# A change to a kernel

A Trainium2 kernel in raw Bass. Each change is traced through the code before it is run; then its result is given, and at the end why.

## The inputs

From the reference program:

~~~python
kernel_name = 'mk_audio_tower_d1_tok_audfeat1024_r4_31e672'
~~~

The reference program's inputs, by name, type and shape:

~~~text
x: float32 [32, 375, 80]
L0_tok_W1: float32 [640, 256]
L0_tok_b1: float32 [256]
L0_tok_W2: float32 [256, 256]
L0_tok_b2: float32 [256]
L0_tok_gamma: float32 [256]
L0_tok_beta: float32 [256]
L0_attn_kernel: float32 [3, 16, 256, 64]
L0_attn_WO: float32 [1, 1024, 256]
L0_ffn_shared_up: float32 [1, 256, 1024]
L0_ffn_shared_down: float32 [1, 1024, 256]
L0_ffn_routed_up: float32 [8, 256, 1024]
L0_ffn_routed_down: float32 [8, 1024, 256]
L0_ffn_router_w: float32 [256, 8]
~~~

## The kernel

This version passes the check below. Parts that the changes do not touch are left out, as marked.

~~~python
from contextlib import ExitStack
import concourse.bass as bass
from concourse import mybir
ALU = mybir.AluOpType
ACT = mybir.ActivationFunctionType
F32 = mybir.dt.float32
F32R = mybir.dt.float32r
I32 = mybir.dt.int32
U32 = mybir.dt.uint32
AX = mybir.AxisListType.X
P = 128
EPS = 1e-5
HI, LO = 0, 1
PASSES = ((HI, HI), (HI, LO), (LO, HI))
class Chain:
    def __init__(self, eng, sem, start=0):
        self.eng, self.sem, self.start, self.n = eng, sem, start, 0
    def then(self, ins):
        self.n += 1
        ins.then_inc(self.sem, 1)
        self.eng.wait_ge(self.sem, self.start + self.n)
def audio_tower_kernel(nc, x, W1, b1, W2, b2, gamma, beta, qkv_w, WO, sh_up, sh_down, rt_up, rt_down, router_w, out):
    B, L, D = x.shape
    STRIDE, FRAMES = 4, 8
    KF = STRIDE * D
    SL = 1 + (L + STRIDE - (L - FRAMES) % STRIDE - FRAMES) // STRIDE
    FG = SL + 1
    TP = 96
    GPITCH = TP + 2
    HD = W2.shape[1]
    MC = HD // P
    GB = 4
    NG = B // GB
    N = GB * TP
    NT = B * TP
    _, H, _, DH = qkv_w.shape
    NJ = H // 2
    SCALE = 1.0 / (DH * DH * H)
    F = sh_up.shape[2]
    FC = F // P
    E = rt_up.shape[0]
    ET = 256
    MAXT = -(-B * SL // ET)
    CAP = MAXT * ET
    KC = (112, 112, 96)
    KO = (0, 112, 224)
    ln_out = nc.dram_tensor("ln_out", (NG, P, 2, MC * N), F32).ap()
    slots = nc.dram_tensor("slots", (E * CAP, HD), F32).ap()
    base = nc.dram_tensor("base", (NG, TP, GB * HD), F32).ap()
    with ExitStack() as ctx:
        def sb(c, name, shape, dt=F32):
            return c.enter_context(nc.sbuf_tensor(name, shape, dt))
        def ps(c, name, shape, dt=F32):
            return c.enter_context(nc.psum_tensor(name, shape, dt))
        def sem(c, name):
            return c.enter_context(nc.semaphore(name))
# ... lines 57 to 66 left out
        top_p = sb(ctx, "top_p", [TP, B, 2])
        slot = sb(ctx, "slot", [TP, 2, B], U32)
# ... lines 69 to 314 left out
        small = [TP, GB, E]
        ex = sb(ctx, "ex", small)
        tops = sb(ctx, "tops", small)
        top_i = sb(ctx, "top_i", small, U32)
        idx = sb(ctx, "idx", [TP, GB, 2])
        mask = sb(ctx, "mask", [TP, 2, GB, E])
        both = sb(ctx, "both", small)
        rank = sb(ctx, "rank", small)
        pick = sb(ctx, "pick", [TP, 2, GB, E])
        slot_f = sb(ctx, "slot_f", [TP, 2, GB])
        slot_now = sb(ctx, "slot_now", [TP, 2, GB], U32)
        row_mx = sb(ctx, "row_mx", [TP, GB])
        row_sum = sb(ctx, "row_sum", [TP, GB])
        next_row = sb(ctx, "next_row", [TP, E])
        numbers = sb(ctx, "numbers", [TP, E])
        before_w = sb(ctx, "before_w", [SL, TP])
        ones_w = sb(ctx, "ones_w", [SL, TP])
        pj_ps = ps(ctx, "pj_ps", [P, 2, 512])
# ... lines 333 to 335 left out
        filled = [sem(ctx, "filled_act"), sem(ctx, "filled_dve")]
        taken = [sem(ctx, "taken_act"), sem(ctx, "taken_dve")]
        h_added = sem(ctx, "h_added")
        affine = sem(ctx, "affine")
        ln = [{k: sem(ctx, "ln%d_%s" % (i + 1, k)) for k in
               ("sq", "log", "root", "square", "scaled", "halved", "rstd", "out", "hi", "lo")} for i in range(2)]
        stored = sem(ctx, "stored")
        kept = sem(ctx, "kept")
        logits_shifted = sem(ctx, "logits_shifted")
        logits_exp = sem(ctx, "logits_exp")
        masks_done = sem(ctx, "masks_done")
        slots_set = sem(ctx, "slots_set")
        scattered = sem(ctx, "scattered")
        cleared = sem(ctx, "cleared")
        probs_there = sem(ctx, "probs_there")
        sending = sem(ctx, "sending")
        r_chain = sem(ctx, "r_chain")
        sh_hi = sem(ctx, "sh_hi")
# ... lines 354 to 356 left out
        with ExitStack() as c:
            NU = 2 * NJ
            VW = 2 * P
# ... lines 360 to 394 left out
            def tiles(kind):
                ahead, behind = kind != "last", kind != "first"
                t = ["q1", "k1", "v00", "v01", "v02", "v03"] + ["mean1"] * ahead + ["q2", "k2", "v10", "v11", "q3", "k3"]
                t += ["var1"] * ahead + ["v12", "v13"] + ["mean2"] * behind + ["q4", "k4"] + ["var2"] * behind
                t += ["v20", "v21", "q5", "k5", "v22", "v23", "q6", "k6"] + ["router", "xt0", "xt1"] * behind
                t += ["q7", "k7", "v30", "v31"] + ["logits"] * behind + ["v32", "v33"]
                t += ["rank"] * behind + ["q0", "k0"] * ahead
                return t
            def bank_of(tile):
                if tile[0] == "v" and tile[1].isdigit():
                    return int(tile[2]) % 2
                return 1 if tile[0] == "k" or tile in ("mean1", "mean2", "router", "logits", "rank") else 0
            SERIES = {"start": ["mean1", "var1", "q0", "k0"], "drain": ["mean2", "var2", "router", "xt0", "xt1", "logits", "rank"]}
            SERIES.update({kind: tiles(kind) for kind in ("first", "middle", "last")})
            def number(g, tile, back=0):
                bank = bank_of(tile)
                series = {kind: [t for t in ts if bank_of(t) == bank] for kind, ts in SERIES.items()}
                size = {kind: len(ts) for kind, ts in series.items()}
                before = size["start"] + size["first"]
                if not isinstance(g, int):
                    return (g - 1) * size["middle"] + (before + series["middle"].index(tile) + 1 - back * size["middle"])
                g -= back
                if g < 0:
                    return series["start"].index(tile) + 1
                if g == 0:
                    return size["start"] + series["first"].index(tile) + 1
                if g < NG - 1:
                    return before + (g - 1) * size["middle"] + series["middle"].index(tile) + 1
                before += (NG - 2) * size["middle"]
                if g == NG - 1:
                    return before + series["last"].index(tile) + 1
                return before + size["last"] + series["drain"].index(tile) + 1
            def ge(eng, s, value):
                if not (isinstance(value, int) and value <= 0):
                    eng.wait_ge(s, value)
            def begin(pe, g, tile):
                ge(pe, taken[bank_of(tile)], number(g, tile) - 1)
            def mean_tile(pe, g, i, n):
                tile = "mean%d" % (i + 1)
                pe.wait_ge(*((affine, n + 1) if i == 0 else (h_added, n + 1)))
                begin(pe, g, tile)
                for m in range(MC):
                    ins = pe.matmul(pj_ps[:, 1, 0:N], mean_w[:, :], hT[:, m, gcols(n)], start=(m == 0), stop=(m == 1))
                ins.then_inc(filled[1], 1)
            def var_tile(pe, g, i, n):
                tile = "var%d" % (i + 1)
                pe.wait_ge(ln[i]["sq"], n + 1)
                begin(pe, g, tile)
                for m in range(MC):
                    ins = pe.matmul(pj_ps[:, 0, 0:N], mean_w[:, :], sq[i][:, m, :], start=(m == 0), stop=(m == 1))
                ins.then_inc(filled[0], 1)
            def router_tile(pe, g, n):
                pe.wait_ge(ln[1]["out"], n + 1)
                begin(pe, g, "router")
                for m in range(MC):
                    ins = pe.matmul(pj_ps[:, 1, 0:N], rw[:, m, :], dev[1][:, m, :], start=(m == 0), stop=(m == 1))
                ins.then_inc(filled[1], 1)
            def rows_tile(pe, g, r, n):
                begin(pe, g, "xt%d" % r)
                for q in range(2):
                    for m in range(MC):
                        b = 2 * r + q
                        ins = pe.transpose(pj_ps[0:TP, 0, q * HD + m * P:q * HD + (m + 1) * P],
                                           dev[1][:, m, b * TP:(b + 1) * TP], ident[:, :])
                ins.then_inc(filled[0], 1)
            def logits_tile(pe, g, n):
                pe.wait_ge(taken[1], number(g, "router"))
                begin(pe, g, "logits")
                for b in range(GB):
                    ins = pe.transpose(pj_ps[0:TP, 1, b * P:(b + 1) * P], lgT[:, b * TP:(b + 1) * TP], ident[:, :])
                ins.then_inc(filled[1], 1)
            def rank_tile(pe, g, n):
                pe.wait_ge(masks_done, n + 1)
                begin(pe, g, "rank")
                pe.matmul(pj_ps[0:TP, 1, 0:GB * E], before_w[:, :], both[0:SL, :, :].rearrange("p b e -> p (b e)"),
                          start=True, stop=False)
                for k in range(1, GB):
                    pe.matmul(pj_ps[0:TP, 1, k * E:GB * E], ones_w[:, :],
                              both[0:SL, 0:GB - k, :].rearrange("p b e -> p (b e)"), start=False, stop=(k == GB - 1))
                for b in range(GB):
                    ins = pe.matmul(pj_ps[0:TP, 1, GB * E:(GB + 1) * E], ones_w[:, :], both[0:SL, b, :],
                                    start=(b == 0), stop=(b == GB - 1))
                ins.then_inc(filled[1], 1)
            def square(act, g, i, n):
                act.wait_ge(taken[1], number(g, "mean%d" % (i + 1)))
                ge(act, ln[i]["rstd"], n)
                act.activation(sq[i][:, :, :], dev[i][:, :, :], ACT.Square).then_inc(ln[i]["sq"], 1)
            def root(act, g, i, n):
                act.wait_ge(filled[0], number(g, "var%d" % (i + 1)))
                ge(act, ln[i]["scaled"], n)
                act.activation(var[i][:, :], pj_ps[:, 0, 0:N], ACT.Identity, bias=eps_c[:, :]).then_inc(taken[0], 1)
                act.wait_ge(taken[0], number(g, "var%d" % (i + 1)))
                ge(act, ln[i]["out"], n)
                act.activation(rstd[i][:, :], var[i][:, :], ACT.Ln).then_inc(ln[i]["log"], 1)
                act.wait_ge(ln[i]["log"], n + 1)
                act.activation(rstd[i][:, :], rstd[i][:, :], ACT.Exp, scale=-0.5).then_inc(ln[i]["root"], 1)
            def halve(act, i, n):
                act.wait_ge(ln[i]["scaled"], n + 1)
                t = sq[i][:, 0, :]
                act.activation(t, t, ACT.Identity, bias=half3_c[:, :], scale=-0.5).then_inc(ln[i]["halved"], 1)
            def hi(act, g, i, n):
                act.wait_ge(ln[i]["out"], n + 1)
                if i == 0:
                    for b in range(2):
                        if not (isinstance(g, int) and g < 0):
                            act.wait_ge(filled[b], number(g, "v3%d" % (2 + b)))
                    act.activation(xg[:, HI, :, :], dev[0][:, :, :], ACT.Copy).then_inc(ln[0]["hi"], 1)
                else:
                    ge(act, stored, n * 16)
                    act.activation(split2[:, HI, :, :], dev[1][:, :, :], ACT.Copy).then_inc(ln[1]["hi"], 1)
            def take_rows(act, g, r, n):
                act.wait_ge(filled[0], number(g, "xt%d" % r))
                if r == 0:
                    ge(act, scattered, n * (2 * GB * 16))
                act.activation(x_rows[:, 2 * r:2 * r + 2, :], pj_ps[0:TP, 0, :].rearrange("p (b n) -> p b n", b=2),
                               ACT.Copy).then_inc(taken[0], 1)
            def exp_logits(act, n):
                act.wait_ge(logits_shifted, n + 1)
                act.activation(ex[:, :, :], ex[:, :, :], ACT.Exp).then_inc(logits_exp, 1)
            def deviation(dve, g, i, n):
                dve.wait_ge(filled[1], number(g, "mean%d" % (i + 1)))
                ge(dve, ln[i]["lo"], n)
                if i == 1:
                    ge(dve, kept, n)
                    if not (isinstance(n, int) and n == 0):
                        dve.wait_ge(filled[0], number(g, "xt1", back=1))
                for m in range(MC):
                    ins = dve.tensor_tensor(dev[i][:, m, :], hT[:, m, gcols(n)], pj_ps[:, 1, 0:N], ALU.subtract)
                ins.then_inc(taken[1], 1)
            def normalise(dve, i, n):
                dve.wait_ge(ln[i]["rstd"], n + 1)
                for m in range(MC):
                    ins = dve.tensor_tensor(dev[i][:, m, :], dev[i][:, m, :], rstd[i][:, :], ALU.mult)
                ins.then_inc(ln[i]["out"], 1)
            def lo(dve, i, n):
                dve.wait_ge(ln[i]["hi"], n + 1)
                to = (xg, split2)[i]
                dve.tensor_tensor(to[:, LO, :, :], dev[i][:, :, :], to[:, HI, :, :], ALU.subtract
                                  ).then_inc(ln[i]["lo"], 1)
            def take_router(dve, g):
                dve.wait_ge(filled[1], number(g, "router"))
                dve.tensor_copy(lgT[:, :], pj_ps[:, 1, 0:N]).then_inc(taken[1], 1)
            R_STEPS = 11
            wide = lambda a: a.unsqueeze(2).broadcast_to(small)
            def route_shift(dve, g, n):
                ch = Chain(dve, r_chain, n * R_STEPS)
                dve.wait_ge(filled[1], number(g, "logits"))
                lg = pj_ps[0:TP, 1, :].rearrange("p (b e) -> p b e", b=GB)[:, :, 0:E]
                dve.tensor_copy(ex[:, :, :], lg).then_inc(taken[1], 1)
                dve.wait_ge(taken[1], number(g, "logits"))
                ch.then(dve.tensor_reduce(row_mx[:, :], ex[:, :, :], AX, ALU.max))
                dve.tensor_tensor(ex[:, :, :], ex[:, :, :], wide(row_mx[:, :]), ALU.subtract).then_inc(logits_shifted, 1)
            def route_top(dve, n):
                ch = Chain(dve, r_chain, n * R_STEPS + 1)
                dve.wait_ge(logits_exp, n + 1)
                ch.then(dve.tensor_reduce(row_sum[:, :], ex[:, :, :], AX, ALU.add))
                ch.then(dve.reciprocal(row_sum[:, :], row_sum[:, :]))
                ch.then(dve.tensor_tensor(ex[:, :, :], ex[:, :, :], wide(row_sum[:, :]), ALU.mult))
                dve.sem_inc(probs_there, 1)
                for b in range(GB):
                    ins = dve.max(out=tops[:, b, :], in_=ex[:, b, :])
                ch.then(ins)
            def route_masks(dve, n):
                ch = Chain(dve, r_chain, n * R_STEPS + 5)
                dve.tensor_copy(top_p[:, bass.ds(n * GB, GB), :], tops[:, :, 0:2])
                for b in range(GB):
                    ins = dve.max_index(out=top_i[:, b, :], in_max=tops[:, b, :], in_values=ex[:, b, :])
                ch.then(ins)
                ch.then(dve.tensor_copy(idx[:, :, :], top_i[:, :, 0:2]))
                every = numbers[:, :].unsqueeze(1).broadcast_to(small)
                for k in range(2):
                    ins = dve.tensor_tensor(mask[:, k, :, :], idx[:, :, k:k + 1].broadcast_to(small), every, ALU.is_equal)
                ch.then(ins)
                dve.tensor_tensor(both[:, :, :], mask[:, 0, :, :], mask[:, 1, :, :], ALU.add).then_inc(masks_done, 1)
            def route_slots(dve, g, n):
                ch = Chain(dve, r_chain, n * R_STEPS + 8)
                dve.wait_ge(filled[1], number(g, "rank"))
                at = pj_ps[0:TP, 1, 0:GB * E].rearrange("p (b e) -> p b e", e=E)
                ch.then(dve.tensor_tensor(rank[:, :, :], at, next_row[:, :].unsqueeze(1).broadcast_to(small), ALU.add))
                dve.tensor_tensor(next_row[:, :], next_row[:, :], pj_ps[0:TP, 1, GB * E:(GB + 1) * E], ALU.add
                                  ).then_inc(taken[1], 1)
                for k in range(2):
                    ins = dve.tensor_tensor(pick[:, k, :, :], mask[:, k, :, :], rank[:, :, :], ALU.mult)
                ch.then(ins)
                ch.then(dve.tensor_reduce(slot_f[:, :, :], pick[:, :, :, :], AX, ALU.add))
                ge(dve, scattered, n * (2 * GB * 16))
                dve.tensor_copy(slot[:, :, bass.ds(n * GB, GB)], slot_f[:, :, :])
                dve.tensor_copy(slot_now[:, :, :], slot_f[:, :, :]).then_inc(slots_set, 1)
            def newton(pool, i, n, step):
                t = sq[i][:, 0, :]
                if step == 0:
                    pool.wait_ge(ln[i]["root"], n + 1)
                    pool.tensor_tensor(t, rstd[i][:, :], rstd[i][:, :], ALU.mult).then_inc(ln[i]["square"], 1)
                    pool.wait_ge(ln[i]["square"], n + 1)
                    pool.tensor_tensor(t, t, var[i][:, :], ALU.mult).then_inc(ln[i]["scaled"], 1)
                else:
                    pool.wait_ge(ln[i]["halved"], n + 1)
                    pool.tensor_tensor(rstd[i][:, :], rstd[i][:, :], t, ALU.mult).then_inc(ln[i]["rstd"], 1)
            def keep(pool, n):
                pool.wait_ge(ln[1]["out"], n + 1)
                pool.tensor_tensor(hT[:, :, gcols(n)], hT[:, :, gcols(n)], dev[1][:, :, :], ALU.add).then_inc(kept, 1)
            def scatter(pool, n, i, rows_at):
                if i == 0:
                    pool.wait_ge(slots_set, n + 1)
                    pool.wait_ge(taken[0], rows_at)
                    pool.wait_ge(cleared, E * 16)
                    pool.sem_inc(sending, 1)
                b, k = divmod(i, 2)
                pool.indirect_dma_start(
                    out=slots, out_offset=bass.IndirectOffsetOnAxis(ap=slot_now[0:SL, k, b:b + 1], axis=0),
                    in_=x_rows[0:SL, b, :], in_offset=None).then_inc(scattered, 16)
# ... lines 606 to 631 left out
            def _(pe):
                def v_tile(g, tile):
                    jj, b = int(tile[1]), int(tile[2])
                    begin(pe, g, tile)
                    k = 0
                    for m in range(MC):
                        for dp, wp in PASSES:
                            at = m * 1024 + jj * VW
                            ins = pe.matmul(pj_ps[0:TP, b % 2, 0:VW], xg[:, dp, m, b * TP:(b + 1) * TP],
                                            wB[:, wp, at:at + VW], start=(k == 0), stop=(k == 5))
                            k += 1
                    ins.then_inc(filled[b % 2], 1)
                def qk_tile(g, tile):
                    t, j = (0, 1)[tile[0] == "k"], int(tile[1])
                    begin(pe, g, tile)
                    k = 0
                    for m in range(MC):
                        for wp, dp in PASSES:
                            at = m * 2048 + t * 1024 + j * P
                            ins = pe.matmul(pj_ps[:, t, 0:N], wA[:, wp, at:at + P], xg[:, dp, m, :],
                                            start=(k == 0), stop=(k == 5))
                            k += 1
                    ins.then_inc(filled[t], 1)
# ... lines 655 to 693 left out
                                            start=(j == 0 and k == 0), stop=(j == NJ - 1 and k == 2))
                    ins.then_inc(wo_done, 1)
                def group(g, behind, ahead):
                    V = {0: "00 01", 1: "02 03", 3: "10 11", 5: "12 13", 7: "20 21", 9: "22 23", 12: "30 31", 13: "32 33"}
                    for s in range(NU):
                        scores(g, s)
                        if s % 2 == 0 and s // 2 + 1 < NJ:
                            qk_tile(g, "q%d" % (s // 2 + 1))
                            qk_tile(g, "k%d" % (s // 2 + 1))
                        if s == NU - 1 and behind:
                            rank_tile(pe, g, g - 1)
                        if s == NU - 1 and ahead:
                            pe.wait_ge(ln[0]["lo"], g + 2)
                            qk_tile(g, "q0")
                            qk_tile(g, "k0")
                        for v in V.get(s, "").split():
                            v_tile(g, "v" + v)
                        for lag, what in ((2, turn), (3, values)):
                            if s >= lag:
                                what(g, s - lag)
                            elif behind:
                                what(g - 1, NU + s - lag)
                        if s % 2 and s >= 5:
                            output(g, (s - 5) // 2)
                        elif s in (1, 3) and behind:
                            output(g - 1, NJ - 2 + s // 2)
                        if s == 1 and ahead:
                            mean_tile(pe, g, 0, g + 1)
                        if s == 4 and ahead:
                            var_tile(pe, g, 0, g + 1)
                        if behind:
                            if s == 5:
                                mean_tile(pe, g, 1, g - 1)
                            if s == 6:
                                var_tile(pe, g, 1, g - 1)
                            if s == 11:
                                router_tile(pe, g, g - 1)
                                rows_tile(pe, g, 0, g - 1)
                                rows_tile(pe, g, 1, g - 1)
                            if s == 12:
                                logits_tile(pe, g, g - 1)
                def start():
                    pe.wait_ge(rw_in, 16)
                    pe.wait_ge(tri_set, 2)
                    mean_tile(pe, -1, 0, 0)
                    var_tile(pe, -1, 0, 0)
                    pe.wait_ge(ln[0]["lo"], 1)
                    qk_tile(-1, "q0")
                    qk_tile(-1, "k0")
# ... lines 743 to 753 left out
            def _(act):
                def take(g, tile):
                    act.wait_ge(filled[0], number(g, tile))
# ... lines 757 to 786 left out
                        ins = act.activation(oT[rows, j % 2, HI, 2 * half:2 * half + 2, :], o4[rows, :, h, :], ACT.Copy)
                    ins.then_inc(o_hi, 1)
                def group(g, behind, ahead):
                    V = {0: "00", 1: "02", 3: "10", 5: "12", 7: "20", 9: "22", 12: "30", 13: "32"}
                    for s in range(NU):
                        if s == 6 and behind:
                            square(act, g, 1, g - 1)
                        if s == 7 and behind:
                            root(act, g, 1, g - 1)
                        if s % 2 == 0 and s // 2 + 1 < NJ:
                            take_q(g, s // 2 + 1, g)
                        if s == NU - 1 and ahead:
                            take_q(g, 0, g + 1)
                        if s in V:
                            take_v(g, "v" + V[s])
                        if s >= 2:
                            take_turned(g, s - 2)
                        elif behind:
                            take_turned(g - 1, NU + s - 2)
                        exps(g, s)
                        if s >= 3:
                            take_o(g, s - 3)
                        elif behind:
                            take_o(g - 1, NU + s - 3)
                        if ahead:
                            if s == 0:
                                normalise_batch(g + 1)
                            if s == 2:
                                square(act, g, 0, g + 1)
                            if s == 4:
                                root(act, g, 0, g + 1)
                            if s == 6:
                                halve(act, 0, g + 1)
                            if s == 14:
                                hi(act, g, 0, g + 1)
                        if behind:
                            if s == 8:
                                halve(act, 1, g - 1)
                            if s == 11:
                                hi(act, g, 1, g - 1)
                                take_rows(act, g, 0, g - 1)
                                take_rows(act, g, 1, g - 1)
                            if s == 13:
                                exp_logits(act, g - 1)
                        if not ahead and s >= 13:
                            shared_hi(s - 13)
                def shared_hi(q):
                    act.wait_ge(filled[1], number(NG - 1, "k7"))
                    act.wait_ge(raw2_in, 32)
                    cols = slice(q * 1024, (q + 1) * 1024)
                    act.activation(wA[:, HI, cols], raw2[:, cols], ACT.Copy).then_inc(sh_hi, 1)
                def start():
                    normalise_batch(0)
                    square(act, -1, 0, 0)
                    root(act, -1, 0, 0)
                    halve(act, 0, 0)
                    hi(act, -1, 0, 0)
                    act.wait_ge(ring_zero, 4)
                    take_q(-1, 0, 0)
# ... lines 846 to 855 left out
            def _(dve):
                def take(g, tile):
                    dve.wait_ge(filled[1], number(g, tile))
                def take_k(g, j, n):
                    take(g, "k%d" % j)
                    ge(dve, scores_done, n * NU + 2 * (j - 1))
                    for h in range(2):
                        rows = slice(h * DH, (h + 1) * DH)
                        ins = dve.tensor_copy(kB[rows, j % 2, :, h, :],
                                              pj_ps[rows, 1, 0:N].rearrange("p (b t) -> p b t", b=GB))
                    ins.then_inc(taken[1], 1)
# ... lines 867 to 871 left out
                def add(n):
                    dve.wait_ge(wo_done, n * NJ + NJ)
                    for m in range(MC):
                        ins = dve.tensor_tensor(hT[:, m, gcols(n)], hT[:, m, gcols(n)], y_ps[:, m, 0:N], ALU.add)
                    ins.then_inc(h_added, 1)
                def shift(g, u):
                    dve.wait_ge(scores_done, g * NU + (u + 1))
                    s4 = s_ps[:, u % 2, 0:4 * TP].rearrange("p (i t) -> p i t", i=4)[:, :, 0:SL]
                    dve.tensor_reduce(mx[:, u % 2, :], s4, AX, ALU.max).then_inc(max_done, 1)
                    ge(dve, turned, g * NU + (u - 3))
                    dve.wait_ge(max_done, g * NU + (u + 1))
                    dve.tensor_tensor(prob[:, u % 4, :, 0:SL], s4, mx[:, u % 2, :].unsqueeze(2).broadcast_to([TP, 4, SL]),
                                      ALU.subtract).then_inc(shifted, 1)
                def total(g, u):
                    dve.wait_ge(exp_done, g * NU + (u + 1))
                    ge(dve, scaled, g * NU + (u - 1))
                    dve.tensor_reduce(sm[:, u % 2, :], prob[:, u % 4, :, 0:SL], AX, ALU.add).then_inc(sum_done, 1)
                    dve.wait_ge(sum_done, g * NU + (u + 1))
                    dve.reciprocal(rc[:, u % 2, :], sm[:, u % 2, :]).then_inc(recip_done, 1)
                def take_o(g, u):
                    j, half = divmod(u, 2)
# ... lines 893 to 897 left out
                        ins = dve.tensor_tensor(oT[rows, j % 2, LO, clips, :], o4[rows, :, h, :],
                                                oT[rows, j % 2, HI, clips, :], ALU.subtract)
                    ins.then_inc(o_lo, 1)
                def group(g, behind, ahead):
                    V = {0: "01", 1: "03", 3: "11", 5: "13", 7: "21", 9: "23", 12: "31", 13: "33"}
                    for s in range(NU):
                        shift(g, s)
                        if s % 2 == 0 and s // 2 + 1 < NJ:
                            take_k(g, s // 2 + 1, g)
                        if s >= 1:
                            total(g, s - 1)
                        elif behind:
                            total(g - 1, NU - 1)
                        if s == NU - 1 and behind:
                            route_slots(dve, g, g - 1)
                        if s == NU - 1 and ahead:
                            take_k(g, 0, g + 1)
                        if s in V:
                            take_v(g, "v" + V[s])
                        if s >= 3:
                            take_o(g, s - 3)
                        elif behind:
                            take_o(g - 1, NU + s - 3)
                        if s == 3 and behind:
                            add(g - 1)
                        if ahead:
                            if s == 1:
                                deviation(dve, g, 0, g + 1)
                            if s == 9:
                                normalise(dve, 0, g + 1)
                            if s == 14:
                                lo(dve, 0, g + 1)
                        if behind:
                            if s == 5:
                                deviation(dve, g, 1, g - 1)
                            if s == 10:
                                normalise(dve, 1, g - 1)
                            if s == 11:
                                lo(dve, 1, g - 1)
                                take_router(dve, g)
                            if s == 12:
                                route_shift(dve, g, g - 1)
                            if s == 13:
                                route_top(dve, g - 1)
                            if s == 14:
                                route_masks(dve, g - 1)
                        if not ahead and s >= 14:
                            shared_lo(s - 14)
                def shared_lo(q):
                    dve.wait_ge(sh_hi, q + 1)
                    cols = slice(q * 1024, (q + 1) * 1024)
                    dve.tensor_tensor(wA[:, LO, cols], raw2[:, cols], wA[:, HI, cols], ALU.subtract)
# ... lines 950 to 971 left out
            def _(pool):
                def group(g, behind, ahead, scattering=True):
                    for u in range(NU):
                        pool.wait_ge(recip_done, g * NU + (u + 1))
                        p = prob[:, u % 4, :, 0:SL]
                        pool.tensor_tensor(p, p, rc[:, u % 2, :].unsqueeze(2).broadcast_to([TP, 4, SL]), ALU.mult
                                           ).then_inc(scaled, 1)
                        if ahead:
                            if u == 4:
                                newton(pool, 0, g + 1, 0)
                            if u == 7:
                                newton(pool, 0, g + 1, 1)
                        if behind:
                            if u == 6:
                                newton(pool, 1, g - 1, 0)
                            if u == 8:
                                newton(pool, 1, g - 1, 1)
                            if u == 11:
                                keep(pool, g - 1)
                        if scattering and u < 2 * GB:
                            scatter(pool, g - 2, u, number(g, "xt1", back=1))
                def start():
# ... lines 994 to 996 left out
                    pool.memset(zeros[:, :], 0.0).then_inc(ring_zero, 1)
                    pool.memset(before_w[:, :], 1.0).then_inc(ones_set, 1)
                    pool.memset(ones_w[:, :], 1.0).then_inc(tri_set, 1)
                    pool.wait_ge(ones_set, 1)
                    pool.affine_select(out=before_w[:, :], in_=before_w[:, :], compare_op=ALU.is_gt, fill=0.0, base=0,
# ... lines 1002 to 1013 left out
        with ExitStack() as c:
            G1 = 3
            YR = 8
# ... lines 1017 to 1070 left out
            LN, LG = NG - 1, NG
# ... lines 1072 to 1349 left out
                def w0_part(q):
                    cols = slice(q * 1024, (q + 1) * 1024)
                    act.activation(wB[:, HI, cols], raw[:, cols], ACT.Copy).then_inc(w0_hi, 1)
# ... lines 1353 to 1398 left out
            def _(dve):
                def split(g, f):
                    dve.wait_ge(gelu_done, g * FC + (f + 1))
                    dve.tensor_copy(act_s[:, HI, f, :], act_f[:, f % 2, :]).then_inc(act_hi, 1)
                    dve.wait_ge(act_hi, g * FC + (f + 1))
                    dve.tensor_tensor(act_s[:, LO, f, :], act_f[:, f % 2, :], act_s[:, HI, f, :], ALU.subtract
                                      ).then_inc(act_lo, 1)
                def add(g):
                    dve.wait_ge(dn_done, g + 1)
                    dve.wait_ge(bt_done, g * 2)
                    for m in range(MC):
                        ins = dve.tensor_tensor(bg[:, m, :], hT[:, m, gcols(g)], dn_ps[:, m, 0:N], ALU.add)
                    ins.then_inc(summed, 1)
# ... lines 1412 to 1427 left out
                def w0_part(q):
                    cols = slice(q * 1024, (q + 1) * 1024)
                    dve.wait_ge(w0_hi, q + 1)
                    dve.tensor_tensor(wB[:, LO, cols], raw[:, cols], wB[:, HI, cols], ALU.subtract).then_inc(w0_lo, 1)
                def splits(g, fs=range(FC)):
                    for f in fs:
                        split(g, f)
# ... lines 1435 to 1456 left out
                splits(0, range(6, FC))
                take_router(dve, LG)
                add(0)
                route_shift(dve, LG, LN)
                route_top(dve, LN)
                splits(1, range(0, 2))
                route_masks(dve, LN)
                splits(1, range(2, 4))
                route_slots(dve, LG, LN)
                splits(1, range(4, FC))
                add(1)
                w0_part(0)
# ... lines 1469 to 1508 left out
_INS = ["x", "L0_tok_W1", "L0_tok_b1", "L0_tok_W2", "L0_tok_b2", "L0_tok_gamma", "L0_tok_beta", "L0_attn_kernel",
        "L0_attn_WO", "L0_ffn_shared_up", "L0_ffn_shared_down", "L0_ffn_routed_up", "L0_ffn_routed_down",
        "L0_ffn_router_w"]
def kernel(**inputs):
# ... lines 1513 to 1517 left out
    for name in _INS:
        a = np.ascontiguousarray(inputs[name])
        arrays[f"in_{name}"] = a
        args.append(nc.dram_tensor(f"in_{name}", a.shape, mybir.dt.from_np(a.dtype), kind="ExternalInput").ap())
    shape = (inputs["x"].shape[0], 93, inputs["L0_tok_W2"].shape[1])
    args.append(nc.dram_tensor("out_0", shape, F32, kind="ExternalOutput").ap())
# ... lines 1524 to 1527 left out
~~~

## The check

Each version is built for the chip and then run in the instruction-level simulator with its race detector on. The run must end, and the outputs must be finite and agree with the reference within bounds. A version can fail by a data race, a semaphore race, a deadlock, NaN or inf, wrong values, a read of memory that it has not written, or a refusal by the build. The simulator fills memory that was never written with NaN and refuses most reads of bytes that still belong to an earlier tile. The race detector takes semaphore waits and drains, with what follows from them, as order. Queue order serves between TensorE's matmuls and transposes, except in the row-tile case below; on another engine it does not order a compute instruction's write after an earlier compute instruction's read, whatever the distance. It also counts as data races, when nothing orders them, two engines on one PSUM bank and 32-partition quadrant, reads included; two matmuls from different row tiles of one tiling mode into one bank and quadrant; and two Pool instructions in which different Q7 cores both read or both write the same 16 partitions, the cores being counted from each operand's start partition. A wait on an engine's compute instruction covers its earlier compute instructions. Most reads of SBUF or PSUM bytes last written under another tensor's name are refused, padding included.

## Change 1, to the kernel above

~~~diff
--- before.py
+++ after.py
@@ -347,6 +347,7 @@
         slots_set = sem(ctx, "slots_set")
         scattered = sem(ctx, "scattered")
         cleared = sem(ctx, "cleared")
+        slots_known = sem(ctx, "slots_known")
         probs_there = sem(ctx, "probs_there")
         sending = sem(ctx, "sending")
         r_chain = sem(ctx, "r_chain")
@@ -397,7 +398,7 @@
                 t = ["q1", "k1", "v00", "v01", "v02", "v03"] + ["mean1"] * ahead + ["q2", "k2", "v10", "v11", "q3", "k3"]
                 t += ["var1"] * ahead + ["v12", "v13"] + ["mean2"] * behind + ["q4", "k4"] + ["var2"] * behind
                 t += ["v20", "v21", "q5", "k5", "v22", "v23", "q6", "k6"] + ["router", "xt0", "xt1"] * behind
-                t += ["q7", "k7", "v30", "v31"] + ["logits"] * behind + ["v32", "v33"]
+                t += ["v30", "v31"] + ["logits"] * behind + ["q7", "k7", "v32", "v33"]
                 t += ["rank"] * behind + ["q0", "k0"] * ahead
                 return t
             def bank_of(tile):
@@ -466,13 +467,14 @@
             def rank_tile(pe, g, n):
                 pe.wait_ge(masks_done, n + 1)
                 begin(pe, g, "rank")
-                pe.matmul(pj_ps[0:TP, 1, 0:GB * E], before_w[:, :], both[0:SL, :, :].rearrange("p b e -> p (b e)"),
+                to = pj_ps[0:TP, 1, 0:(GB + 1) * E]
+                pe.matmul(to[:, 0:GB * E], before_w[:, :], both[0:SL, :, :].rearrange("p b e -> p (b e)"),
                           start=True, stop=False)
                 for k in range(1, GB):
-                    pe.matmul(pj_ps[0:TP, 1, k * E:GB * E], ones_w[:, :],
+                    pe.matmul(to[:, k * E:GB * E], ones_w[:, :],
                               both[0:SL, 0:GB - k, :].rearrange("p b e -> p (b e)"), start=False, stop=(k == GB - 1))
                 for b in range(GB):
-                    ins = pe.matmul(pj_ps[0:TP, 1, GB * E:(GB + 1) * E], ones_w[:, :], both[0:SL, b, :],
+                    ins = pe.matmul(to[:, GB * E:(GB + 1) * E], ones_w[:, :], both[0:SL, b, :],
                                     start=(b == 0), stop=(b == GB - 1))
                 ins.then_inc(filled[1], 1)
             def square(act, g, i, n):
@@ -534,52 +536,71 @@
             def take_router(dve, g):
                 dve.wait_ge(filled[1], number(g, "router"))
                 dve.tensor_copy(lgT[:, :], pj_ps[:, 1, 0:N]).then_inc(taken[1], 1)
-            R_STEPS = 11
+            R_STEPS = 10
             wide = lambda a: a.unsqueeze(2).broadcast_to(small)
-            def route_shift(dve, g, n):
-                ch = Chain(dve, r_chain, n * R_STEPS)
+            def route(dve, n, step, at=None):
+                done = lambda ins: ins.then_inc(r_chain, 1)
+                before = ("copy", "max", "shift", "sum", "recip", "scale", "top", "index", "expert", "masks", "both",
+                          "rank", "pick", "slots").index(step)
+                if step in ("max", "shift", "recip", "scale", "top", "index", "expert", "masks", "both", "pick", "slots"):
+                    dve.wait_ge(r_chain, n * R_STEPS + (before if before < 3 else before - 1 if before < 11 else before - 3))
+                if step == "copy":
+                    done(dve.tensor_copy(ex[:, :, :], at))
+                elif step == "max":
+                    done(dve.tensor_reduce(row_mx[:, :], ex[:, :, :], AX, ALU.max))
+                elif step == "shift":
+                    dve.tensor_tensor(ex[:, :, :], ex[:, :, :], wide(row_mx[:, :]), ALU.subtract
+                                      ).then_inc(logits_shifted, 1)
+                elif step == "sum":
+                    dve.wait_ge(logits_exp, n + 1)
+                    done(dve.tensor_reduce(row_sum[:, :], ex[:, :, :], AX, ALU.add))
+                elif step == "recip":
+                    done(dve.reciprocal(row_sum[:, :], row_sum[:, :]))
+                elif step == "scale":
+                    done(dve.tensor_tensor(ex[:, :, :], ex[:, :, :], wide(row_sum[:, :]), ALU.mult))
+                elif step == "top":
+                    dve.sem_inc(probs_there, 1)
+                    for b in range(GB):
+                        ins = dve.max(out=tops[:, b, :], in_=ex[:, b, :])
+                    done(ins)
+                elif step == "index":
+                    dve.tensor_copy(top_p[:, bass.ds(n * GB, GB), :], tops[:, :, 0:2])
+                    for b in range(GB):
+                        ins = dve.max_index(out=top_i[:, b, :], in_max=tops[:, b, :], in_values=ex[:, b, :])
+                    done(ins)
+                elif step == "expert":
+                    done(dve.tensor_copy(idx[:, :, :], top_i[:, :, 0:2]))
+                elif step == "masks":
+                    every = numbers[:, :].unsqueeze(1).broadcast_to(small)
+                    for k in range(2):
+                        ins = dve.tensor_tensor(mask[:, k, :, :], idx[:, :, k:k + 1].broadcast_to(small), every, ALU.is_equal)
+                    done(ins)
+                elif step == "both":
+                    dve.tensor_tensor(both[:, :, :], mask[:, 0, :, :], mask[:, 1, :, :], ALU.add).then_inc(masks_done, 1)
+                elif step == "rank":
+                    ranks = at[:, 0:GB * E].rearrange("p (b e) -> p b e", e=E)
+                    dve.tensor_tensor(rank[:, :, :], ranks, next_row[:, :].unsqueeze(1).broadcast_to(small), ALU.add)
+                    done(dve.tensor_tensor(next_row[:, :], next_row[:, :], at[:, GB * E:(GB + 1) * E], ALU.add))
+                elif step == "pick":
+                    for k in range(2):
+                        ins = dve.tensor_tensor(pick[:, k, :, :], mask[:, k, :, :], rank[:, :, :], ALU.mult)
+                    done(ins)
+                elif step == "slots":
+                    dve.tensor_reduce(slot_f[:, :, :], pick[:, :, :, :], AX, ALU.add).then_inc(slots_known, 1)
+                    ge(dve, scattered, n * (2 * GB * 16))
+                    dve.wait_ge(slots_known, n + 1)
+                    dve.tensor_copy(slot[:, :, bass.ds(n * GB, GB)], slot_f[:, :, :])
+                    dve.tensor_copy(slot_now[:, :, :], slot_f[:, :, :]).then_inc(slots_set, 1)
+            def take_ranks(dve, g, n):
+                dve.wait_ge(filled[1], number(g, "rank"))
+                route(dve, n, "rank", pj_ps[0:TP, 1, 0:(GB + 1) * E])
+                dve.wait_ge(r_chain, n * R_STEPS + 9)
+                dve.sem_inc(taken[1], 1)
+            def take_logits(dve, g, n):
                 dve.wait_ge(filled[1], number(g, "logits"))
-                lg = pj_ps[0:TP, 1, :].rearrange("p (b e) -> p b e", b=GB)[:, :, 0:E]
-                dve.tensor_copy(ex[:, :, :], lg).then_inc(taken[1], 1)
-                dve.wait_ge(taken[1], number(g, "logits"))
-                ch.then(dve.tensor_reduce(row_mx[:, :], ex[:, :, :], AX, ALU.max))
-                dve.tensor_tensor(ex[:, :, :], ex[:, :, :], wide(row_mx[:, :]), ALU.subtract).then_inc(logits_shifted, 1)
-            def route_top(dve, n):
-                ch = Chain(dve, r_chain, n * R_STEPS + 1)
-                dve.wait_ge(logits_exp, n + 1)
-                ch.then(dve.tensor_reduce(row_sum[:, :], ex[:, :, :], AX, ALU.add))
-                ch.then(dve.reciprocal(row_sum[:, :], row_sum[:, :]))
-                ch.then(dve.tensor_tensor(ex[:, :, :], ex[:, :, :], wide(row_sum[:, :]), ALU.mult))
-                dve.sem_inc(probs_there, 1)
-                for b in range(GB):
-                    ins = dve.max(out=tops[:, b, :], in_=ex[:, b, :])
-                ch.then(ins)
-            def route_masks(dve, n):
-                ch = Chain(dve, r_chain, n * R_STEPS + 5)
-                dve.tensor_copy(top_p[:, bass.ds(n * GB, GB), :], tops[:, :, 0:2])
-                for b in range(GB):
-                    ins = dve.max_index(out=top_i[:, b, :], in_max=tops[:, b, :], in_values=ex[:, b, :])
-                ch.then(ins)
-                ch.then(dve.tensor_copy(idx[:, :, :], top_i[:, :, 0:2]))
-                every = numbers[:, :].unsqueeze(1).broadcast_to(small)
-                for k in range(2):
-                    ins = dve.tensor_tensor(mask[:, k, :, :], idx[:, :, k:k + 1].broadcast_to(small), every, ALU.is_equal)
-                ch.then(ins)
-                dve.tensor_tensor(both[:, :, :], mask[:, 0, :, :], mask[:, 1, :, :], ALU.add).then_inc(masks_done, 1)
-            def route_slots(dve, g, n):
-                ch = Chain(dve, r_chain, n * R_STEPS + 8)
-                dve.wait_ge(filled[1], number(g, "rank"))
-                at = pj_ps[0:TP, 1, 0:GB * E].rearrange("p (b e) -> p b e", e=E)
-                ch.then(dve.tensor_tensor(rank[:, :, :], at, next_row[:, :].unsqueeze(1).broadcast_to(small), ALU.add))
-                dve.tensor_tensor(next_row[:, :], next_row[:, :], pj_ps[0:TP, 1, GB * E:(GB + 1) * E], ALU.add
-                                  ).then_inc(taken[1], 1)
-                for k in range(2):
-                    ins = dve.tensor_tensor(pick[:, k, :, :], mask[:, k, :, :], rank[:, :, :], ALU.mult)
-                ch.then(ins)
-                ch.then(dve.tensor_reduce(slot_f[:, :, :], pick[:, :, :, :], AX, ALU.add))
-                ge(dve, scattered, n * (2 * GB * 16))
-                dve.tensor_copy(slot[:, :, bass.ds(n * GB, GB)], slot_f[:, :, :])
-                dve.tensor_copy(slot_now[:, :, :], slot_f[:, :, :]).then_inc(slots_set, 1)
+                route(dve, n, "copy", pj_ps[0:TP, 1, :].rearrange("p (b e) -> p b e", b=GB)[:, :, 0:E])
+                dve.wait_ge(r_chain, n * R_STEPS + 1)
+                dve.sem_inc(taken[1], 1)
             def newton(pool, i, n, step):
                 t = sq[i][:, 0, :]
                 if step == 0:
@@ -694,18 +715,12 @@
                                             start=(j == 0 and k == 0), stop=(j == NJ - 1 and k == 2))
                     ins.then_inc(wo_done, 1)
                 def group(g, behind, ahead):
-                    V = {0: "00 01", 1: "02 03", 3: "10 11", 5: "12 13", 7: "20 21", 9: "22 23", 12: "30 31", 13: "32 33"}
+                    V = {0: "00 01", 1: "02 03", 3: "10 11", 5: "12 13", 7: "20 21", 9: "22 23", 11: "30 31", 12: "32 33"}
                     for s in range(NU):
                         scores(g, s)
                         if s % 2 == 0 and s // 2 + 1 < NJ:
                             qk_tile(g, "q%d" % (s // 2 + 1))
                             qk_tile(g, "k%d" % (s // 2 + 1))
-                        if s == NU - 1 and behind:
-                            rank_tile(pe, g, g - 1)
-                        if s == NU - 1 and ahead:
-                            pe.wait_ge(ln[0]["lo"], g + 2)
-                            qk_tile(g, "q0")
-                            qk_tile(g, "k0")
                         for v in V.get(s, "").split():
                             v_tile(g, "v" + v)
                         for lag, what in ((2, turn), (3, values)):
@@ -713,6 +728,12 @@
                                 what(g, s - lag)
                             elif behind:
                                 what(g - 1, NU + s - lag)
+                            if s == NU - 1 and lag == 2 and behind:
+                                rank_tile(pe, g, g - 1)
+                            if s == NU - 1 and lag == 2 and ahead:
+                                pe.wait_ge(ln[0]["lo"], g + 2)
+                                qk_tile(g, "q0")
+                                qk_tile(g, "k0")
                         if s % 2 and s >= 5:
                             output(g, (s - 5) // 2)
                         elif s in (1, 3) and behind:
@@ -726,11 +747,11 @@
                                 mean_tile(pe, g, 1, g - 1)
                             if s == 6:
                                 var_tile(pe, g, 1, g - 1)
-                            if s == 11:
+                            if s == 10:
                                 router_tile(pe, g, g - 1)
                                 rows_tile(pe, g, 0, g - 1)
                                 rows_tile(pe, g, 1, g - 1)
-                            if s == 12:
+                            if s == 11:
                                 logits_tile(pe, g, g - 1)
                 def start():
                     pe.wait_ge(rw_in, 16)
@@ -787,7 +808,7 @@
                         ins = act.activation(oT[rows, j % 2, HI, 2 * half:2 * half + 2, :], o4[rows, :, h, :], ACT.Copy)
                     ins.then_inc(o_hi, 1)
                 def group(g, behind, ahead):
-                    V = {0: "00", 1: "02", 3: "10", 5: "12", 7: "20", 9: "22", 12: "30", 13: "32"}
+                    V = {0: "00", 1: "02", 3: "10", 5: "12", 7: "20", 9: "22", 11: "30", 12: "32"}
                     for s in range(NU):
                         if s == 6 and behind:
                             square(act, g, 1, g - 1)
@@ -817,16 +838,16 @@
                                 root(act, g, 0, g + 1)
                             if s == 6:
                                 halve(act, 0, g + 1)
-                            if s == 14:
+                            if s == 12:
                                 hi(act, g, 0, g + 1)
                         if behind:
-                            if s == 8:
+                            if s == 7:
                                 halve(act, 1, g - 1)
-                            if s == 11:
+                            if s == 10:
                                 hi(act, g, 1, g - 1)
                                 take_rows(act, g, 0, g - 1)
                                 take_rows(act, g, 1, g - 1)
-                            if s == 13:
+                            if s == 12:
                                 exp_logits(act, g - 1)
                         if not ahead and s >= 13:
                             shared_hi(s - 13)
@@ -898,18 +919,27 @@
                         ins = dve.tensor_tensor(oT[rows, j % 2, LO, clips, :], o4[rows, :, h, :],
                                                 oT[rows, j % 2, HI, clips, :], ALU.subtract)
                     ins.then_inc(o_lo, 1)
+                def routing(s, place, n):
+                    plan = {12: ("max", "shift", ""), 13: ("sum", "recip", "scale top"), 14: ("index", "expert", "masks both"),
+                            15: ("", "", "pick slots")}
+                    for step in plan.get(s, ("", "", ""))[place].split():
+                        route(dve, n, step)
                 def group(g, behind, ahead):
-                    V = {0: "01", 1: "03", 3: "11", 5: "13", 7: "21", 9: "23", 12: "31", 13: "33"}
+                    V = {0: "01", 1: "03", 3: "11", 5: "13", 7: "21", 9: "23", 11: "31", 12: "33"}
                     for s in range(NU):
                         shift(g, s)
+                        if behind:
+                            routing(s, 0, g - 1)
                         if s % 2 == 0 and s // 2 + 1 < NJ:
                             take_k(g, s // 2 + 1, g)
                         if s >= 1:
                             total(g, s - 1)
                         elif behind:
                             total(g - 1, NU - 1)
+                        if behind:
+                            routing(s, 1, g - 1)
                         if s == NU - 1 and behind:
-                            route_slots(dve, g, g - 1)
+                            take_ranks(dve, g, g - 1)
                         if s == NU - 1 and ahead:
                             take_k(g, 0, g + 1)
                         if s in V:
@@ -923,24 +953,21 @@
                         if ahead:
                             if s == 1:
                                 deviation(dve, g, 0, g + 1)
-                            if s == 9:
+                            if s == 10:
                                 normalise(dve, 0, g + 1)
-                            if s == 14:
+                            if s == 12:
                                 lo(dve, 0, g + 1)
                         if behind:
                             if s == 5:
                                 deviation(dve, g, 1, g - 1)
+                            if s == 9:
+                                normalise(dve, 1, g - 1)
                             if s == 10:
-                                normalise(dve, 1, g - 1)
-                            if s == 11:
                                 lo(dve, 1, g - 1)
                                 take_router(dve, g)
-                            if s == 12:
-                                route_shift(dve, g, g - 1)
-                            if s == 13:
-                                route_top(dve, g - 1)
-                            if s == 14:
-                                route_masks(dve, g - 1)
+                            if s == 11:
+                                take_logits(dve, g, g - 1)
+                            routing(s, 2, g - 1)
                         if not ahead and s >= 14:
                             shared_lo(s - 14)
                 def shared_lo(q):
@@ -979,14 +1006,14 @@
                         if ahead:
                             if u == 4:
                                 newton(pool, 0, g + 1, 0)
-                            if u == 7:
+                            if u == 8:
                                 newton(pool, 0, g + 1, 1)
                         if behind:
                             if u == 6:
                                 newton(pool, 1, g - 1, 0)
-                            if u == 8:
+                            if u == 7:
                                 newton(pool, 1, g - 1, 1)
-                            if u == 11:
+                            if u == 10:
                                 keep(pool, g - 1)
                         if scattering and u < 2 * GB:
                             scatter(pool, g - 2, u, number(g, "xt1", back=1))
@@ -1457,12 +1484,19 @@
                 splits(0, range(6, FC))
                 take_router(dve, LG)
                 add(0)
-                route_shift(dve, LG, LN)
-                route_top(dve, LN)
-                splits(1, range(0, 2))
-                route_masks(dve, LN)
+                take_logits(dve, LG, LN)
+                for step in ("max", "shift", "sum", "recip", "scale", "top"):
+                    route(dve, LN, step)
+                splits(1, range(0, 1))
+                route(dve, LN, "index")
+                route(dve, LN, "expert")
+                splits(1, range(1, 2))
+                route(dve, LN, "masks")
+                route(dve, LN, "both")
                 splits(1, range(2, 4))
-                route_slots(dve, LG, LN)
+                take_ranks(dve, LG, LN)
+                route(dve, LN, "pick")
+                route(dve, LN, "slots")
                 splits(1, range(4, FC))
                 add(1)
                 w0_part(0)
~~~

### Trace

1. Hunks in order.
- A semaphore `slots_known` is added.
- `tiles`: `q7 k7` move behind `v30 v31` and `logits` (pj_ps banks 0 and 1).
- `rank_tile`: the same addresses, reached through `to`.
- `R_STEPS` goes from 11 to 10. `route_shift`, `route_top`, `route_masks` and `route_slots` become `route(step)` with a computed wait on `r_chain`, plus `take_ranks` and `take_logits`, which release bank 1 by `dve.sem_inc(taken[1], 1)`.
- PE group: v30..v33 and the router, rows and logits tiles come one step earlier; rank, q0 and k0 follow `turn`.
- ACT group: V, `hi`, `halve`, `take_rows` and `exp_logits` come earlier.
- DVE group: `routing(s, place, n)` spreads the steps; `normalise`, `lo` and `take_router` move.
- Pool group: `newton` steps and `keep` move.
- The last phase calls the steps one by one.

2. Tile order, taking NU = 16 (`NU = 2 * NJ`, and V and q7 fit NJ = 8). PE issues q6 k6, router, xt0, xt1 at s=10; v30 v31, logits at s=11; q7 k7, v32 v33 at s=12; rank, q0 k0 at s=15. The new list has exactly this order. Bank 0 takers (ACT): q6, xt0, xt1 at 10, v30 at 11, q7 then v32 at 12, q0 at 15. Bank 1 takers (DVE): k6, router at 10, v31, logits at 11, k7, v33 at 12, rank, k0 at 15. Both agree with `number`.

3. `rank_tile`: `to[:, k*E:GB*E]` has the same base and columns as before. Nothing changes.

4. Can the moved layer-norm steps deadlock? ACT `halve(1)` at s=7 waits for Pool `newton` step 0 at u=6, which needs `recip_done` from DVE `total(6)` at s=7, which needs `exps(6)` on ACT at s=6, and `root`, which ACT issues at the top of s=7. No cycle. Pool u=7 step 1 needs `total(7)` (DVE s=8); `normalise(1)` follows at s=9. Pool u=8 needs `total(8)` (DVE s=9); `normalise(0)` follows at s=10. `hi(0)` at s=12 waits on v32 and v33, issued by PE at s=12 after k7 and q7 are taken, both before `hi`/`lo` in their queues. `exp_logits` at ACT s=12 needs step `shift` at DVE s=12 place 1, after `total(11)`, whose exps came at ACT s=11. These close on the printed lines; bodies of `exps`, `turn` and `take_turned` are left out.

5. Count the `r_chain` increments of one n, each `done(...)`: copy 1, max 2, sum 3, recip 4, scale 5, top 6, index 7, expert 8, masks 9, rank 10, pick 11. `shift`, `both` and `slots` increment other semaphores. The total is 11, while `R_STEPS` is 10. The old code had 1 + 4 + 3 + 3 = 11, agreeing with its 11; there the slot_f reduce was counted and the logits copy was not. Now copy is counted in and the reduce is counted out, so 11 stays right.

6. The waits, with `before` the place in the list, at n = 0: max 1, shift 2, recip 4-1=3, scale 4, top 5, index 6, expert 7, masks 8, both 9. Each equals the number after its producer, so these are right for n = 0. Then pick: 12-3 = 9; slots: 13-3 = 10. Rank's own increment makes the value 10, and pick's makes it 11. Pick therefore waits for a value that masks already gave, and slots for one that rank gave. `take_ranks` waits for `n * R_STEPS + 9` = 9, also already met by masks.

7. Does something else order these? Take g = 1, n = 0, the first group with work behind, at s=15. `both` at s=14 already waited for 9, so in `take_ranks` the lines `dve.wait_ge(r_chain, n * R_STEPS + 9)` and `dve.sem_inc(taken[1], 1)` pass while the two rank instructions, which read `pj_ps[0:TP, 1, ...]`, may still run. `sem_inc` is not attached to those instructions. The Trainium skill's PSUM page says that a sequencer instruction waits only for earlier instructions to be dispatched, not to complete, so such an increment signals no completion.

8. On PE, after rank come `pe.wait_ge(ln[0]["lo"], g + 2)`, q0, then k0. `lo(0)` was issued on DVE at s=12, before rank. q0 waits on `taken[0]`, which ACT raises for v32. k0's `begin` waits `taken[1] >= number - 1`, exactly the increment of step 7. k0 then writes bank 1, partitions 0 to 127, the same bank and quadrants that DVE is reading. No other printed wait orders the DVE reads before this write. This is an unordered PE write against a DVE read, and the same PSUM page calls that pairing on one bank and quadrant a collision.

9. Further on in the same step s=15: `pick` reads `rank[:, :, :]`, written by the first rank instruction. Between them on DVE stand `take_k`, which waits on PE and `scores_done`, and `take_o(g, 12)`, partly left out, which belongs to an attention unit that needs no rank. Neither of the printed waits covers rank's completion. The Vector engine page says that a read after a write on that engine without a semaphore can be stale. `slots` likewise waits for 10, met by rank, while the `pick` it reduces is still unfinished.

10. From n = 1 on the gap widens: `r_chain` already stands at 11 when copy starts, and `take_logits` waits for 1*10+1 = 11. The release of bank 1 then precedes the logits copy as well, and `max` reads `ex` with no wait on the copy. At n = 2 the surplus is 2. All waits are too low, never too high, so no wait on `r_chain` can hang.

11. Is it a semaphore race instead? Both `r_chain` and `taken[1]` are raised only in DVE order. `both`'s wait for masks at s=14 covers the earlier v33 copy, so the `sem_inc` finds the earlier `taken[1]` increments landed, and k0's copy follows it in the queue. The counts are reached in a fixed order here; what is missing is order over memory.

12. `slots_known`: one increment per n and a wait for n + 1, before both copies of slot_f. Sound. In the last phase the same low waits recur, with the surplus grown to NG - 1.

13. Weighing: the tile order and layer-norm moves hold. The wrong `r_chain` arithmetic is met first at g = 1, s=15, in the PSUM bank 1 release before k0 and in pick's read of rank. Both are missing orders on every schedule, so the race detector should report a data race before any wrong value is compared.

Verdict before the run: it fails with a data race (chance of passing: 3 in 100).

### Result

The version failed with a data race.

~~~text
RaceCondition: Single-core race (core 0)
WRITE(next_row) without proper synchronization with prior op READ(next_row) which is DVE instruction #421, but this WRITE is only synchronized with DVE instructions through #419.
Prior Instruction I-4292 : DVE TensorTensor wait:S[filled_dve]>=R[DVE_tmp_4289] out=[dt.float32@rank_set:[[32, 96], [1, 32]]] in=[dt.float32@pj_ps_set+512:[[1024, 96], [1, 32]], dt.float32@next_row_set:[[8, 96], [0, 4], [1, 8]]] op=AluOpType.add 
Current Instruction I-4293 : DVE TensorTensor out=[dt.float32@next_row_set:[[8, 96], [1, 8]]] in=[dt.float32@next_row_set:[[8, 96], [1, 8]], dt.float32@pj_ps_set+544:[[1024, 96], [1, 8]]] op=AluOpType.add  update:S[r_chain]++1
~~~

## Trying a fix

The message names a hazard inside step "rank" that the trace passed over. I-4292, DVE instruction #421, adds `next_row` into `rank`; I-4293 overwrites `next_row`, ordered only through #419. Formerly `ch.then` counted the first add and waited; the new plain `dve.tensor_tensor(rank...)` dropped both. This repair counts that read and waits before the write: 10 for `rank`, then 11 for `next_row`, 12 for `pick`. Steps 5 to 10 of the trace found the related low counts, still to be cured: with twelve increments, `R_STEPS` becomes 12, `take_ranks` waits for 11, and the subtraction of 3 goes, so `pick` waits for 12-1 = 11 and `slots` for 13-1 = 12. Reusing `r_chain` in `route` serves the groups and the last phase alike.

~~~diff
--- before.py
+++ after.py
@@ -537,5 +537,5 @@
                 dve.wait_ge(filled[1], number(g, "router"))
                 dve.tensor_copy(lgT[:, :], pj_ps[:, 1, 0:N]).then_inc(taken[1], 1)
-            R_STEPS = 10
+            R_STEPS = 12
             wide = lambda a: a.unsqueeze(2).broadcast_to(small)
             def route(dve, n, step, at=None):
@@ -544,5 +544,5 @@
                           "rank", "pick", "slots").index(step)
                 if step in ("max", "shift", "recip", "scale", "top", "index", "expert", "masks", "both", "pick", "slots"):
-                    dve.wait_ge(r_chain, n * R_STEPS + (before if before < 3 else before - 1 if before < 11 else before - 3))
+                    dve.wait_ge(r_chain, n * R_STEPS + (before if before < 3 else before - 1))
                 if step == "copy":
                     done(dve.tensor_copy(ex[:, :, :], at))
@@ -580,5 +580,6 @@
                 elif step == "rank":
                     ranks = at[:, 0:GB * E].rearrange("p (b e) -> p b e", e=E)
-                    dve.tensor_tensor(rank[:, :, :], ranks, next_row[:, :].unsqueeze(1).broadcast_to(small), ALU.add)
+                    done(dve.tensor_tensor(rank[:, :, :], ranks, next_row[:, :].unsqueeze(1).broadcast_to(small), ALU.add))
+                    dve.wait_ge(r_chain, n * R_STEPS + 10)
                     done(dve.tensor_tensor(next_row[:, :], next_row[:, :], at[:, GB * E:(GB + 1) * E], ALU.add))
                 elif step == "pick":
@@ -595,5 +596,5 @@
                 dve.wait_ge(filled[1], number(g, "rank"))
                 route(dve, n, "rank", pj_ps[0:TP, 1, 0:(GB + 1) * E])
-                dve.wait_ge(r_chain, n * R_STEPS + 9)
+                dve.wait_ge(r_chain, n * R_STEPS + 11)
                 dve.sem_inc(taken[1], 1)
             def take_logits(dve, g, n):
~~~

The wait for 10 puts the `next_row` write after its read; the wait for 11 puts both bank reads before the release, and `pick` and `slots` follow their producers. Each n raises `r_chain` exactly twelve times, so no printed wait exceeds its count. The remaining risks are a use of `r_chain` in left-out lines and a fault of the moved attention or layer-norm steps that stopping here hid; the printed waits support those moves, so passing is likely. Chance of passing: 85 in 100.

The patched version passed the check.

The run confirms the wait between the two `next_row` instructions and the new counts together; no run tested a hunk alone, and the patched version was not run on a chip. The patch cures the fault and keeps the reordering. `pick` needs only the rank add (10), yet waits for 11; that adds nothing, because `take_ranks` has already held the DVE queue until 11. The counts 11 and 12 are not forced: the `next_row` add could raise `taken[1]` itself, as before the change, with eleven increments of `r_chain` for each n.

## Why change 1 failed

The check's rule decides: off TensorE, queue order does not order a compute instruction's write after an earlier compute instruction's read. Before the change, the wait inside `ch.then` stood between the two adds.

For a chip the neighbouring low counts are the clearer harm: by the pages that the trace names, the early bank 1 release and the reduce of a just-written `pick` can hurt (not run). For `pick`'s read of `rank`, at least one DVE instruction, the `next_row` add, intervenes.

The trace in hindsight. The verdict was right, reached by a neighbouring cause: the missing wait at the rank step was located, but the reported pair on `next_row` was missed. Steps 6 and 7 came nearest. Step 13 holds for the `r_chain` arithmetic, of which it speaks, but misses the first fault: the write of `next_row` right after its reader comes earlier and was reported.

Step 9 is right that no printed wait covers `rank`, but it leaves out that, by the page it cites, one intervening DVE instruction removes the stale read. The recounts in steps 5, 6 and 10 hold. Step 10 is false, inside a group, where it says that `max` reads `ex` with no wait on the copy: at s=12 `shift(g, s)` comes first and waits on `max_done` for a DVE instruction issued after the copy, which covers the copy. In the last phase `max` follows `take_logits` directly, and there the statement holds. The patched version has neither further fault: `pick` waits for 11, `slots` for 12, and the release follows a wait for both bank reads. The runs do not test those two pairs by themselves. Step 4 and part of step 9 rested on left-out bodies.

To carry over. When a chained helper that waits after each instruction is split into steps with computed waits, check every pair on the engine that the helper's waits ordered, adjacent or not, in which one instruction writes bytes that the other reads or writes, and recount the increments against the per-round constant.
